# A change to a kernel

A Trainium2 kernel in raw Bass. Each change is traced through the code before it is run; then its result is given, and at the end why.

## The inputs

From the reference program:

~~~python
kernel_name = 'mk_sandwich_d1_jaxref_r8_e04fa8'
_drawn_inputs = setup_inputs
def setup_inputs(seed: int=0):
    np.random.seed(seed)
    _w = jnp.asarray
    def _L0_attn_setup():
        import jax, jax.numpy as jnp
        import numpy as np
        DIM = 256
        HIDDEN = 256
        HEADS = 4
        HD = HIDDEN // HEADS
        EPS = 1e-06
        BATCH = 4
        SEQ = 256
        key = jax.random.key(seed)
        k0, k1, k2, k3 = jax.random.split(key, 4)
        s = 0.02
        x = jax.random.normal(k0, (BATCH, SEQ, DIM), dtype=jnp.float32)
        W_in = jax.random.normal(k1, (HIDDEN, DIM), dtype=jnp.float32) * s
        W_gate = jax.random.normal(k2, (4 * HIDDEN, HIDDEN), dtype=jnp.float32) * s
        b_gate = jnp.zeros((4 * HIDDEN,), dtype=jnp.float32)
        rms_w = jnp.ones((HD,), dtype=jnp.float32)
        W_out = jax.random.normal(k3, (DIM, HIDDEN), dtype=jnp.float32) * s
        return {'x': x, 'W_in': W_in, 'W_gate': W_gate, 'b_gate': b_gate, 'rms_w': rms_w, 'W_out': W_out}
    _L0_attn_in = _L0_attn_setup()
    def _L0_ffn_setup():
        import jax, jax.numpy as jnp
        import numpy as np
        ALPHA = 1.702
        LIMIT = 7.0
        TOP_K = 4
        B, S, H = (1, 128, 256)
        E, D = (16, 256)
        key = jax.random.key(seed)
        ks = jax.random.split(key, 7)
        s = 0.02
        return {'hidden_states': jax.random.normal(ks[0], (B, S, H), dtype=jnp.float32), 'router_weight': jax.random.normal(ks[1], (E, H), dtype=jnp.float32) * s, 'router_bias': jax.random.normal(ks[2], (E,), dtype=jnp.float32) * s, 'gate_up_proj': jax.random.normal(ks[3], (E, H, 2 * D), dtype=jnp.float32) * s, 'gate_up_proj_bias': jax.random.normal(ks[4], (E, 2 * D), dtype=jnp.float32) * s, 'down_proj': jax.random.normal(ks[5], (E, D, H), dtype=jnp.float32) * s, 'down_proj_bias': jax.random.normal(ks[6], (E, H), dtype=jnp.float32) * s}
    _L0_ffn_in = _L0_ffn_setup()
    _d = {'L0_attn_x': _L0_attn_in['x'], 'L0_attn_W_in': _L0_attn_in['W_in'], 'L0_attn_W_gate': _L0_attn_in['W_gate'], 'L0_attn_b_gate': _L0_attn_in['b_gate'], 'L0_attn_rms_w': _L0_attn_in['rms_w'], 'L0_attn_W_out': _L0_attn_in['W_out'], 'L0_ffn_router_weight': _L0_ffn_in['router_weight'], 'L0_ffn_router_bias': _L0_ffn_in['router_bias'], 'L0_ffn_gate_up_proj': _L0_ffn_in['gate_up_proj'], 'L0_ffn_gate_up_proj_bias': _L0_ffn_in['gate_up_proj_bias'], 'L0_ffn_down_proj': _L0_ffn_in['down_proj'], 'L0_ffn_down_proj_bias': _L0_ffn_in['down_proj_bias']}
    _x0 = _d['L0_attn_x']
    _d['L0_attn_x'] = jax.random.normal(jax.random.fold_in(jax.random.key(seed), 1), (16, 256, 256), dtype=_x0.dtype)
    del _x0
    return _d
def setup_inputs(seed=0):
    import zlib
    import numpy as np
    out = dict(_drawn_inputs(seed))
    spreads = {'L0_attn_b_gate': (0.0, 0.1), 'L0_attn_rms_w': (1.0, 0.2)}
    factors = {}
    for name, (base, spread) in spreads.items():
        noise = np.random.default_rng([zlib.crc32(name.encode()), seed]).standard_normal(out[name].shape)
        drawn = base * np.exp(spread * noise) if base else spread * noise
        out[name] = jnp.asarray(drawn.astype(out[name].dtype))
    for name, factor in factors.items():
        out[name] = (out[name] * factor).astype(out[name].dtype)
    return out
~~~

## The kernel

This version passes the check below. Parts that the changes do not touch are left out, as marked.

~~~python
# ... lines 1 to 6 stand in the diff
TOKENS = BATCH * SEQ
HEADS, HD = 4, 64
PAIRS = 2
KT = DIM // P
BLK = 512
BT = BLK // P
NBLK = TOKENS // BLK
NTILE = TOKENS // P
GATES = 4 * DIM
CHUNKS = GATES // P
E, TOPK, FF = 16, 4, 256
ROW = DIM + 2 * E
REGION = TOKENS + P
# ... lines 20 to 30 stand in the diff
PART = 1024
PARTS_GU, PARTS_DN = E * KT * 2 * FF // PART, E * KT * DIM // PART
PARTS = PARTS_GU + PARTS_DN
LATE = 6
AHEAD = 3
EARLY_SPLIT = 8
X_BITS, A_BITS = 11, 9
PER_TURN = 96
C_IDENT, C_HALF, C_IOTA, C_BASE, C_DEST, C_SEL = 0, 128, 130, 146, 162, 178
# ... lines 40 to 47 stand in the diff
    c = np.zeros((P, C_LEN), np.float32)
    p = np.arange(P)
    c[:, C_IDENT:C_IDENT + P] = np.eye(P)
    c[:, C_HALF:C_HALF + 2] = (p[:, None] // HD) == np.arange(2)
    c[:, C_IOTA:C_IOTA + E] = np.arange(E)
    c[:, C_BASE:C_BASE + E] = np.arange(E) * REGION
    c[:, C_DEST:C_DEST + BT * TOPK] = (TOPK * (P * np.arange(BT)[None, :, None] + p[:, None, None])
                                       + np.arange(TOPK)).reshape(P, -1)
    for j in range(BT):
        for q in range(PAIRS):
            for half in range(2):
                lo = C_SEL + (j * PAIRS + q) * P + half * HD
# ... lines 60 to 67 stand in the diff
    for e in range(E):
        for part in range(3):
            b[32 * part + e, B_PICK + e * P:B_PICK + (e + 1) * P] = 1.0
    return c, b
class Link:
    def __init__(self, eng, sem):
        self.eng, self.sem, self.n, self.turn = eng, sem, 0, 0
    def __call__(self, ins, apart=False):
        ins.then_inc(self.sem, 1)
        self.n += 1
        self.eng.wait_ge(self.sem, self.n + self.turn)
        if apart:
            self.eng.nop(nofuse=True)
    def send(self, ins):
        ins.then_inc(self.sem, 1)
        self.n += 1
        return self.n + self.turn
    def wait(self, count):
        self.eng.wait_ge(self.sem, count)
    def start(self, i, per):
        self.turn, self.per, self.first = i * per, per, self.n
    def stop(self, turns):
        assert self.n - self.first == self.per, (self.n - self.first, self.per)
        self.n, self.turn = self.first + self.per * turns, 0
def build(nc, x, w_in, w_gate, b_gate, rms_w, w_out, w_router, b_router, w_gu, b_gu, w_dn, b_dn,
          cst, cstb, out):
    f32, bf16, f16 = mybir.dt.float32, mybir.dt.bfloat16, mybir.dt.float16
    i32, u32 = mybir.dt.int32, mybir.dt.uint32
# ... lines 96 to 98 left out
    ds = bass.ds
    ctx = ExitStack()
    with ctx:
        def sb(name, shape, dt=f32):
# ... lines 103 to 110 stand in the diff
        KB = sb("KB", [P, B_LEN], bf16)
        Wd = sb("Wd", [P, NTILE, E])
        bias_gu = sb("bias_gu", [P, 2 * FF], bf16)
        Bdn = sb("Bdn", [E, DIM])
        tab_row = sb("tab_row", [1, TILES], i32)
        tab_e = sb("tab_e", [1, TILES], i32)
        tab_pad = sb("tab_pad", [1, E], i32)
        small = sb("small", [P, 1024])
        arena = sb("arena", [P, 11552])
        PS = ctx.enter_context(nc.psum_tensor("PS", [P, 8, 512], f32))
        W16 = W[:, :].bitcast(f16)
        KBf = W[:, 0:B_LEN]
        ident = K[:, C_IDENT:C_IDENT + P]
        triB, oneB = KB[:, B_TRI:B_TRI + P], KB[:, B_ONE:B_ONE + P]
        at = [0]
        def cut(n, parts=P):
            lo = at[0]
            at[0] += n
            assert at[0] <= 11552
            return arena[0:parts, lo:lo + n]
        WcT = cut(KT * GATES).rearrange("p (k g) -> p k g", k=KT)
        WoT = cut(PAIRS * DIM).rearrange("p (k g) -> p k g", k=PAIRS)
        WrT = cut(KT * E).rearrange("p (k g) -> p k g", k=KT)
        xn = cut(BT * DIM).rearrange("p (j d) -> p j d", j=BT)
        xT = cut(KT * BLK).rearrange("p (k t) -> p k t", k=KT)
        stage = at[0]
        g_o = [cut(PAIRS * BLK).rearrange("p (k t) -> p k t", k=PAIRS) for _ in range(2)]
        cell = [cut(PAIRS * BLK).rearrange("p (k t) -> p k t", k=PAIRS) for _ in range(2)]
        WgT = arena[:, stage:stage + KT * GATES].rearrange("p (k g) -> p k g", k=KT)
        WiT = arena[:, stage + KT * GATES:stage + KT * GATES + KT * DIM].rearrange("p (k g) -> p k g", k=KT)
# ... lines 141 to 143 left out
        bias_src = arena[:, stage - KT * BLK - BT * DIM:stage - KT * BLK - BT * DIM + 2 * FF]
        spread = [arena[:, stage - KT * BLK - BT * DIM + 2 * FF + n * P:
                        stage - KT * BLK - BT * DIM + 2 * FF + (n + 1) * P] for n in range(2)]
        bias_rest = arena[:, stage + 2 * PART:stage + 3 * PART]
# ... lines 148 to 166 stand in the diff
        yz = [cut(BT * DIM).rearrange("p (j d) -> p j d", j=BT) for _ in range(2)]
        zin = [W[:, n * PART:(n + 1) * PART].rearrange("p (k d) -> p k d", k=TOPK) for n in range(ZIN)]
        zs = [W[:, n * PART:(n + 1) * PART].rearrange("p (u k d) -> p u k d", u=2, k=2)
              for n in range(ZIN, ZIN + ZIN // 2)]
        sat = [0]
        def tiny(n, dt=f32, parts=P):
            lo = sat[0]
            sat[0] += n
            assert sat[0] <= 1024
            v = small[0:parts, lo:lo + n]
            return v if dt == f32 else v.bitcast(dt)
        bG = tiny(CHUNKS)
        rmsw = tiny(1)
        bR = tiny(E)
        mv1 = tiny(NTILE * 2).rearrange("p (j s) -> p j s", s=2)
        r1 = tiny(NTILE)
        nv, na, nb_, ny = tiny(NTILE), tiny(NTILE), tiny(NTILE), tiny(NTILE)
        st2 = tiny(BT * 6).rearrange("p (j s) -> p j s", s=6)
        mv2 = tiny(BT * 2).rearrange("p (j s) -> p j s", s=2)
        mv3 = tiny(BT * 2).rearrange("p (j s) -> p j s", s=2)
        mr1 = tiny(NTILE)
        rs = tiny(BT + BT * HEADS)
        r2, mr2, mr3 = tiny(BT), tiny(BT), tiny(BT)
        rT = tiny(P, parts=BT * HEADS)
        top = tiny(BT * 8).rearrange("p (j s) -> p j s", s=8)
        topi = tiny(BT * 8, u32).rearrange("p (j s) -> p j s", s=8)
        logit = tiny(BT * E).rearrange("p (j s) -> p j s", s=E)
        topf = tiny(BT * TOPK).rearrange("p (j s) -> p j s", s=TOPK)
        wexp = tiny(BT * TOPK).rearrange("p (j s) -> p j s", s=TOPK)
        wsum = tiny(BT)
        dest = tiny(BT * TOPK).rearrange("p (j s) -> p j s", s=TOPK)
        slotf = tiny(BT * TOPK).rearrange("p (j s) -> p j s", s=TOPK)
        slot = [tiny(BT * TOPK, i32) for _ in range(2)]
        nt_col, dl_col, end_col = [tiny(1, parts=E) for _ in range(3)]
        cnt_i = tiny(1, i32, parts=E)
        ssq = tiny(PARTS)
# ... lines 203 to 209 stand in the diff
        chosen = sb("chosen", [P, BT, E], bf16)
        before = sb("before", [P, E], bf16)
        mstep = sb("mstep", [P, E])
        ended = xT[0:E, 0, 0:TILES]
        rowf = xT[0:1, 1, 0:TILES]
        s_const, s_w, s_moe, s_gate = sem("s_const"), sem("s_w"), sem("s_moe"), sem("s_gate")
        s_last = sem("s_last")
        s_late, squared, peak_ready, peak_mm = sem("s_late"), sem("squared"), sem("peak_ready"), sem("peak_mm")
        scale_ready, high_done, low_done = sem("scale_ready"), sem("high_done"), sem("low_done")
        s_x = [sem(f"s_x{b}") for b in range(2)]
        bias_zero, bias_in, bias_done = sem("bias_zero"), sem("bias_in"), sem("bias_done")
# ... lines 221 to 232 left out
        slot_ready = sem("slot_ready")
        rows_sent = [sem(f"rows_sent{b}") for b in range(2)]
        rows_free = sem("rows_free")
        v_link = sem("v_link")
# ... lines 237 to 247 stand in the diff
        zz_ready, zz_free = sem("zz_ready"), sem("zz_free")
        sT_mm, sT_ready = sem("sT_mm"), sem("sT_ready")
        rz_ready, yz_ready, yo_ready = sem("rz_ready"), sem("yz_ready"), sem("yo_ready")
# ... lines 251 to 267 left out
        def experts(eng, first, n):
            _, values = nc.values_load_multi_w_load_instructions(
                tab_e[0:1, ds(first, n)], engines=[eng], min_val=0, max_val=E - 1,
                skip_runtime_bounds_check_because="the table holds counts, capped at the last expert")
            return values
        def tiles(step, name=None):
            known = []
            for j in range(TILES + 3):
                if name and j + 2 >= len(known) and len(known) < TILES:
                    known += experts(name, len(known), min(HELD, TILES - len(known)))
                if name:
                    step(j, known[j] if j < TILES else None, known[j - 3] if j >= 3 else None)
                else:
                    step(j)
        def source(c):
            return W[:, ds((c + AHEAD) * PART, PART)]
        def halves(c, down):
            both = W16[:, ds(c * (2 * PART), 2 * PART)].rearrange("p (e h x) -> p h e x", e=2 if down else 1, h=2)
# ... lines 286 to 289 left out
        def _(sp):
            sp.sem_inc(rows_free, 2)
            sp.sem_inc(low_done, AHEAD)
            sp.sem_inc(squared, 1)
            sp.sem_inc(zz_free, ZIN // 2)
            sp.sem_inc(y2_ready, 2)
            sp.sem_inc(yz_ready, 2)
            def load_x(b):
                sp.dma_start(X[:, BT * b:BT * (b + 1), :], x_v[:, BT * b:BT * (b + 1), :]).then_inc(s_x[b % 2], 16)
            sp.dma_start(WiT, w_in).then_inc(s_gate, 16)
            sp.dma_start(WgT, w_gate).then_inc(s_gate, 16)
            load_x(0)
            sp.dma_start(K[:, :], cst).then_inc(s_const, 16)
            load_x(1)
            sp.dma_start(KBf, cstb).then_inc(s_const, 16)
            sp.dma_start(WoT, w_out).then_inc(s_w, 16)
            sp.dma_start(WrT, w_router).then_inc(s_w, 16)
            sp.dma_start(bG, b_gate).then_inc(s_w, 16)
            sp.dma_start(rmsw, rms_w).then_inc(s_w, 16)
            sp.dma_start(bR, b_router).then_inc(s_w, 16)
            for b in range(2, NBLK):
# ... lines 311 to 316 stand in the diff
                sp.dma_start(W[:, (lo + AHEAD) * PART:(hi + AHEAD) * PART],
                             w[:, (lo - first) * PART:(hi - first) * PART]).then_inc(done, 16)
            for c in range(0, PARTS - LATE, 2):
                load_weights(c, c + 2, s_moe)
            sp.wait_ge(bias_zero, 1)
            for part in range(3):
                sp.dma_start(bias_src[32 * part:32 * part + E, :], b_gu).then_inc(bias_in, 16)
            sp.wait_ge(y_mm, NBLK)
            for c in range(PARTS - LATE, PARTS - 2, 2):
                load_weights(c, c + 2, s_late)
            sp.wait_ge(log_mm, NBLK)
            load_weights(PARTS - 2, PARTS, s_last)
            sp.wait_ge(tab_ready, 1)
            pad = K[:, C_PAD:C_PAD + ROW]
# ... lines 331 to 347 stand in the diff
            z_v = expert_out[0:ZROWS, :].rearrange("(n p k) d -> n p k d", p=P, k=TOPK)
            def load_z(n, u):
                sp.dma_start(zin[u], z_v[ds(n, 1), :, :, :].rearrange("n p k d -> (n p) k d")).then_inc(z_in[u], 16)
            for u in range(ZIN):
                load_z(u, u)
            with sp.Fori(1, NTILE // ZIN) as i:
                for u in range(ZIN):
                    sp.wait_ge(zs_ready, ZIN * i + (u + 1 - ZIN))
                    load_z(ZIN * i + u, u)
            sp.wait_ge(out_sent, 16 * NBLK)
        @block.tensor
        def _(pe):
            mm = nc.tensor.matmul
            pe.wait_ge(s_gate, 16 * 2)
            for n in range(2):
                for m in range(KT):
                    for k in range(KT):
                        last = mm(PS[:, 2 * n + m, :], WiT[:, k, m * P:(m + 1) * P],
                                  WgT[:, k, n * 512:(n + 1) * 512], start=(k == 0), stop=(k == KT - 1))
                    last.then_inc(wc_mm, 1)
            def transposes_x(t):
                pe.wait_ge(xn_ready, t + 1)
                for k in range(KT):
                    for j in range(BT):
                        last = nc.tensor.transpose(PS[:, k, j * P:(j + 1) * P], xn[:, j, k * P:(k + 1) * P], ident)
                    last.then_inc(xT_mm, 1)
            def gates(t, c, first):
                if first or c >= 2:
                    pe.wait_ge(gate_act, 8 * t + (c - 1))
                for k in range(KT):
                    if c == 0:
                        pe.wait_ge(xT_ready, 2 * t + (k + 1))
                    last = mm(PS[:, 2 + c % 2, :], WcT[:, k, c * P:(c + 1) * P], xT[:, k, :],
# ... lines 381 to 389 left out
            def rms_transpose(t):
                pe.wait_ge(rms_ready, t + 1)
                nc.tensor.transpose(PS[0:BT * HEADS, 6, P:2 * P], rs[:, BT:BT + BT * HEADS], ident).then_inc(rT_mm, 1)
# ... lines 393 to 435 left out
            def peaks(which):
                pe.wait_ge(peak_ready, which + 1)
                nc.tensor.transpose(PS[:, 2, which * P:(which + 1) * P], spread[which], ident).then_inc(peak_mm, 1)
# ... lines 439 to 462 left out
            pe.wait_ge(s_const, 32)
# ... lines 464 to 470 left out
            mm(PS[0:E, 1, 0:1], before[:, :], KB[:, B_ONE:B_ONE + 1], start=True, stop=True).then_inc(cnt_mm, 1)
            pe.wait_ge(nt_ready, 1)
            mm(PS[0:E, 2, 0:1], K[0:E, C_TRI16:C_TRI16 + E], nt_col, start=True, stop=True).then_inc(end_mm, 1)
            pe.wait_ge(cmp_ready, 1)
            mm(PS[0:1, 3, 0:TILES], K[0:E, C_TRI16 + E - 1:C_TRI16 + E], ended, start=True, stop=True)
            mm(PS[0:1, 4, 0:TILES], dl_col, ended, start=True, stop=True).then_inc(tab_mm, 1)
            pe.wait_ge(tab_ready, 1)
            peaks(1)
            pe.wait_ge(bias_done, 1)
            pe.wait_ge(low_done, PARTS + AHEAD)
            def tile_transposes(j):
                pe.wait_ge(xg_in[j % UN], 16 * (j // UN + 1))
# ... lines 483 to 486 left out
            def gate_up(j, e):
# ... lines 488 to 497 left out
                last.then_inc(gu_mm, 1)
            def act_transposes(j):
                pe.wait_ge(act_ready, j + 1)
# ... lines 501 to 504 left out
            def down(j, e):
                pe.wait_ge(y2_ready, j + 1)
                pe.wait_ge(ah_ready, j + 1)
                pe.wait_ge(al_ready, j + 1)
                acc = PS[:, 6 + j % 2, 0:DIM]
                w = W16[:, ds(e * PART + PARTS_GU * 2 * PART, PART)]
                for k in range(KT):
                    hi, lo = [w[:, h * PART // 2 + k * DIM:h * PART // 2 + (k + 1) * DIM] for h in range(2)]
                    mm(acc, ah[j % 2][:, k, :], hi, start=(k == 0), stop=False)
                    mm(acc, ah[j % 2][:, k, :], lo, start=False, stop=False)
                    last = mm(acc, al[j % 2][:, k, :], hi, start=False, stop=(k == KT - 1))
                last.then_inc(y2_mm, 1)
            def tile_step(j, new, old):
                if j == 0:
                    tile_transposes(0)
                if j + 1 < TILES:
                    tile_transposes(j + 1)
                if j >= 2 and j - 2 < TILES:
                    act_transposes(j - 2)
                if j >= 3:
                    down(j - 3, old)
                if j < TILES:
                    gate_up(j, new)
            tiles(tile_step, mybir.EngineType.PE)
            def transpose_weights(g, b):
                pe.wait_ge(ws_ready, g + 1)
                for u in range(BT):
                    last = nc.tensor.transpose(PS[0:E, b, u * P:(u + 1) * P], ws[b][:, u, :], ident)
                last.then_inc(sT_mm, 1)
            def combine(g, b, more=True):
                pe.wait_ge(sT_ready, g + 1)
                pe.wait_ge(yz_ready, g + 1)
                for h in range(2):
                    for u in range(2):
                        mm(PS[:, 2 + 2 * b + h, u * DIM:(u + 1) * DIM], sT[b][:, (2 * h + u) * P:(2 * h + u + 1) * P],
                           Bdn[:, :], start=(u == 0), stop=False)
                if more:
# ... lines 542 to 548 stand in the diff
                    combine(2 * i + b, b)
            combine(NBLK - 2, 0)
            combine(NBLK - 1, 1, False)
        @block.scalar
        def _(act):
# ... lines 554 to 563 left out
            def gate_chunk(t, c, s0):
                kind, q = c // 2, c % 2
# ... lines 566 to 572 left out
                nc.scalar.activation((g_c, g_i, g_f, g_o[s0 % 2])[kind][:, q, :], PS[:, 2 + c % 2, :],
                                     ACT.Exp if kind == 1 else ACT.Tanh, bias=bG[:, c:c + 1],
                                     scale=1.0 if kind < 2 else 0.5).then_inc(gate_act, 1)
                if c == 5:
                    act.wait_ge(gate_act, 8 * t + 6)
                    copy(g_f, g_f, bias=0.5, scale=0.5).then_inc(f_ready, 1)
            def norm_x(t):
                for j in range(BT):
                    n = ds(BT * t + j, 1)
# ... lines 582 to 592 left out
            def square(t, par, later):
# ... lines 594 to 596 left out
                nc.scalar.activation(csq, cell[par], ACT.Square).then_inc(csq_ready, 1)
# ... lines 598 to 600 left out
            def tanh_c(t):
                act.wait_ge(cn_ready, t + 1)
                nc.scalar.activation(cn, cn, ACT.Tanh, scale=rmsw).then_inc(tanh_ready, 1)
# ... lines 604 to 616 left out
            def squares(c):
                act.wait_ge(squared, c + 1)
                nc.scalar.activation(junk, source(c), ACT.Square, accum_out=ssq[:, ds(c, 1)]).then_inc(squared, 1)
            def high(c, down):
                act.wait_ge(low_done, c + 1)
                hi, lo = halves(c, down)
                nc.scalar.activation(hi, source(c).rearrange("p (e x) -> p e x", e=2 if down else 1), ACT.Copy,
                                     scale=w_scale[down]).then_inc(high_done, 1)
            def step(s, s0, i=None):
# ... lines 626 to 630 left out
                for c in range(CHUNKS):
# ... lines 632 to 637 left out
                    if c == CHUNKS - 1 and s0 == NBLK:
                        act.wait_ge(scale_ready, 1)
# ... lines 640 to 664 left out
                    if i is not None and c == 4:
# ... lines 666 to 683 left out
            act.wait_ge(scale_ready, 2)
# ... lines 685 to 687 left out
            def evac_tile(j):
                act.wait_ge(tr_mm, j + 1)
                copy(xh[j % 2], PS[:, j % 2, 0:DIM].rearrange("p (k t) -> p k t", k=KT),
                     scale=float(2 ** X_BITS)).then_inc(xh_ready, 1)
            def tile_step(j):
                if j == 0:
                    evac_tile(0)
# ... lines 695 to 709 stand in the diff
                    copy(yb[u], PS[:, 6 + (j + 1) % 2, 0:DIM], scale=wgt[u]).then_inc(y2_ready, 1)
            tiles(tile_step)
            def store(g):
                act.wait_ge(yo_ready, g + 1)
                act.dma_start(out_v[:, ds(BT * g, BT), :], X[:, ds(BT * g, BT), :]).then_inc(out_sent, 16)
            def stage_weights(g, b):
                copy(ws[b], Wd[:, ds(BT * g, BT), :]).then_inc(ws_ready, 1)
# ... lines 717 to 721 left out
            for g in range(NBLK + 2):
# ... lines 723 to 727 left out
                if g >= 2:
                    act.wait_ge(rz_ready, g - 1)
                    for u in range(BT):
                        last = nc.scalar.activation(
                            yz[b][:, u, :], PS[:, 2 + 2 * b + u // 2, (u % 2) * DIM:(u % 2 + 1) * DIM],
                            ACT.Identity, bias=mr2[:, u:u + 1], scale=r2[:, u:u + 1])
# ... lines 734 to 738 left out
        def _(pool):
            def wait(s, n):
                pool.wait_ge(s, n)
                if not isinstance(n, int):
                    pool.nop(nofuse=True)
            def scatter(t):
# ... lines 745 to 747 left out
                for jk in range(BT * TOPK):
# ... lines 749 to 751 left out
                    idx = slot[b][:, jk:jk + 1].bitcast(u32)
                    pool.indirect_dma_start(routed, bass.IndirectOffsetOnAxis(ap=idx, axis=0),
                                            rows[b][:, jk // TOPK, :], None).then_inc(rows_sent[lane], 16)
                for lane in range(2):
                    pool.wait_ge(rows_sent[lane], 16 * per * (t + 1))
# ... lines 757 to 784 stand in the diff
                    wait(zz_free, (ZIN // 2) * i + (u // 2 + 1))
                pool.tensor_tensor(zs[u // 2][:, u % 2], zin[u][:, 0:2, :], zin[u][:, 2:4, :], ALU.add).then_inc(zs_ready, 1)
            with pool.Fori(0, NTILE // ZIN) as i:
# ... lines 788 to 790 left out
        def _(dve):
            v = nc.vector
            L = Link(dve, v_link)
            def newton(w, o, last=None):
                a, b, y, s = na[:, 0:w], nb_[:, 0:w], ny[:, 0:w], nv[:, 0:w]
                L(v.tensor_scalar(a.bitcast(i32), s.bitcast(i32), 1, None, ALU.logical_shift_right))
                L(v.tensor_scalar(y.bitcast(i32), a.bitcast(i32), -1.0, MAGIC, ALU.mult, ALU.add))
                for n in range(3):
                    L(v.tensor_tensor(a, y, y, ALU.mult))
                    L(v.scalar_tensor_tensor(b, a, -0.5, s, ALU.mult, ALU.mult))
                    (last if last and n == 2 else L)(
                        v.scalar_tensor_tensor(y if n < 2 else o, b, 1.5, y, ALU.add, ALU.mult))
            v.memset(before[:, :], 0.0).then_inc(before_ready, 1)
            def stats_x(place):
                for j in range(BT):
                    last = v.bn_stats(st2[:, j, :], X[:, ds(place + j, 1), :].rearrange("p n d -> p (n d)"))
# ... lines 807 to 810 left out
                L(v.tensor_copy(mv1[:, ds(place, BT), :], mv2))
            def norms_x(lo, hi):
                L(v.tensor_scalar(nv[:, 0:hi - lo], mv1[:, lo:hi, 1], LN_EPS, None, ALU.add))
                newton(hi - lo, r1[:, lo:hi])
                v.scalar_tensor_tensor(mr1[:, lo:hi], mv1[:, lo:hi, 0], -1.0, r1[:, lo:hi], ALU.mult,
                                       ALU.mult).then_inc(r1_ready, 1)
# ... lines 817 to 820 left out
            v.tensor_scalar(bG[:, 4:8], bG[:, 4:8], 0.5, None, ALU.mult).then_inc(half_b, 1)
            dve.wait_ge(s_const, 32)
# ... lines 823 to 859 left out
            def block_norms(t, mid, old):
# ... lines 861 to 872 left out
                if old:
                    v.scalar_tensor_tensor(mr3, mv3[:, :, 0], -1.0, rs[:, 0:BT], ALU.mult, ALU.mult).then_inc(r3_ready, 1)
# ... lines 875 to 877 left out
            def y_norm(done=r2_ready):
# ... lines 879 to 881 left out
                L.wait(n)
                n = L.send(v.tensor_scalar(y.bitcast(i32), a.bitcast(i32), -1.0, MAGIC, ALU.mult, ALU.add))
                for turn in range(3):
                    yield
                    L.wait(n)
                    n = L.send(v.tensor_tensor(a, y, y, ALU.mult))
                    yield
                    L.wait(n)
                    n = L.send(v.scalar_tensor_tensor(b, a, -0.5, x, ALU.mult, ALU.mult))
                    yield
                    L.wait(n)
                    n = L.send(v.scalar_tensor_tensor(r2 if turn == 2 else y, b, 1.5, y, ALU.add, ALU.mult))
                yield
                L.wait(n)
                v.scalar_tensor_tensor(mr2, mv2[:, :, 0], -1.0, r2, ALU.mult, ALU.mult).then_inc(done, 1)
            def scale_cell(t, par):
                dve.wait_ge(rb_mm, t + 1)
                v.tensor_tensor(cn, cell[par], PS[:, 4:6, :], ALU.mult).then_inc(cn_ready, 1)
            def hidden(t, par):
                dve.wait_ge(tanh_ready, t + 1)
                v.scalar_tensor_tensor(hT, g_o[par], 1.0, cn, ALU.add, ALU.mult).then_inc(h_ready, 1)
            JK = [P, BT, TOPK, E]
            def choose(t, par):
                dve.wait_ge(log_mm, t + 1)
                L(v.tensor_tensor(logit, PS[:, 7, 0:BT * E].rearrange("p (j e) -> p j e", e=E),
                                  bR.unsqueeze(1).to_broadcast([P, BT, E]), ALU.add), True)
# ... lines 908 to 913 left out
                v.tensor_tensor(wexp, top[:, :, 0:TOPK], top[:, :, 0:1].to_broadcast([P, BT, TOPK]),
                                ALU.subtract).then_inc(wdiff, 1)
                L(v.tensor_copy(topf, topi[:, :, 0:TOPK]))
                L(v.tensor_tensor(oh[:, :, :, :], K[:, C_IOTA:C_IOTA + E].unsqueeze(1).unsqueeze(1).to_broadcast(JK),
                                  topf.unsqueeze(3).to_broadcast(JK), ALU.is_equal))
                with nc.allow_low_precision("counts up to four are exact in bfloat16"):
                    v.tensor_reduce(chosen[:, :, :], oh[:, :, :, :].rearrange("p j k e -> p j e k"), AX,
                                    ALU.add).then_inc(chosen_ready, 1)
            def row_tails(t, par):
                def product(src):
                    return L.send(v.tensor_tensor(prod[:, :, :, :], oh[:, :, :, :], src.unsqueeze(3).to_broadcast(JK),
                                                  ALU.mult))
                def total(o):
                    return L.send(v.tensor_reduce(o, prod[:, :, :, :].rearrange("p j k e -> p j e k"), AX, ALU.add))
                Wb = Wd[:, ds(BT * t, BT), :]
                n = product(dest)
                dve.wait_ge(wexp_ready, t + 1)
# ... lines 931 to 937 stand in the diff
                L.send(v.tensor_scalar(dest, dest, float(TOPK * BLK), None, ALU.add))
                n = L.send(v.tensor_tensor(wexp, wexp, wsum.unsqueeze(2).to_broadcast([P, BT, TOPK]), ALU.mult))
                yield
                L.wait(n)
                n = product(wexp)
                yield
                L.wait(n)
# ... lines 945 to 951 stand in the diff
                dve.wait_ge(rank_mm, t + 1)
                L(v.tensor_tensor(slot_e[:, :, :], PS[:, 7, 256:256 + BT * E].rearrange("p (j e) -> p j e", e=E),
                                  K[:, C_BASE:C_BASE + E].unsqueeze(1).to_broadcast([P, BT, E]), ALU.add))
                L(v.tensor_tensor(prod[:, :, :, :], oh[:, :, :, :],
                                  slot_e[:, :, :].unsqueeze(2).to_broadcast(JK), ALU.mult))
                L(v.tensor_reduce(slotf, prod[:, :, :, :], AX, ALU.add))
                v.tensor_copy(slot[par].rearrange("p (j k) -> p j k", k=TOPK), slotf).then_inc(slot_ready, 1)
                L(v.tensor_reduce(mstep[:, :], chosen[:, :, :].rearrange("p j e -> p e j"), AX, ALU.add))
                v.tensor_tensor(before[:, :], before[:, :], mstep[:, :], ALU.add).then_inc(before_ready, 1)
            def alternate(one, other):
                chains = [one, other]
# ... lines 963 to 966 left out
            def scales(which):
# ... lines 968 to 970 left out
                v.tensor_copy(spread[which], peak.to_broadcast([P, P])).then_inc(peak_ready, 1)
                dve.wait_ge(peak_mm, which + 1)
                L(v.tensor_reduce(peak_all, PS[:, 2, which * P:(which + 1) * P], AX, ALU.max))
# ... lines 974 to 979 stand in the diff
                    power(w_scale[0], -1, 205)
# ... lines 981 to 991 stand in the diff
                dve.nop(nofuse=True)
                hi, lo = halves(c, down)
                v.scalar_tensor_tensor(lo, source(c).rearrange("p (e x) -> p e x", e=2 if down else 1), w_scale[down],
                                       hi, ALU.mult, ALU.subtract).then_inc(low_done, 1)
# ... lines 996 to 1002 stand in the diff
                yield L(v.tensor_copy(mid_part, rest))
                yield L(v.tensor_tensor(rest, rest, mid_part, ALU.subtract))
                yield v.tensor_copy(bias_gu[64:96, :], rest[64:96, :]).then_inc(bias_done, 1)
            def step(s, s0, i=None):
# ... lines 1007 to 1018 left out
                if s0 == NBLK:
                    dve.wait_ge(xT_mm, KT * NBLK)
                    v.memset(bias_src, 0.0).then_inc(bias_zero, 1)
# ... lines 1022 to 1047 left out
            L(v.tensor_tensor(tab_pad[:, :], PS[0:1, 0, 0:E], K[0:1, C_BASE:C_BASE + E], ALU.add))
            L(v.tensor_scalar(cnt_i, PS[0:E, 1, 0:1], float(P - 1), None, ALU.add))
            L(v.tensor_scalar(cnt_i, cnt_i, 7, None, ALU.logical_shift_right))
            L(v.tensor_copy(nt_col, cnt_i))
            v.tensor_scalar(dl_col, nt_col, -float(P), float(REGION), ALU.mult, ALU.add).then_inc(nt_ready, 1)
            low(EARLY_SPLIT - 2, 0)
            dve.wait_ge(end_mm, 1)
            L(v.tensor_copy(end_col, PS[0:E, 2, 0:1]))
            v.tensor_scalar(ended, K[0:E, C_TILE:C_TILE + TILES], end_col, None, ALU.is_ge).then_inc(cmp_ready, 1)
            low(EARLY_SPLIT - 1, 0)
# ... lines 1058 to 1064 stand in the diff
            for c in range(EARLY_SPLIT, PARTS_GU):
                low(c, 0)
                next(parts, None)
            with dve.Fori(0, PARTS_DN // 4) as i:
                for n in range(PARTS_GU, PARTS_GU + 4):
                    low(4 * i + n, 1)
            def x_low(j):
                dve.wait_ge(xh_ready, j + 1)
                v.scalar_tensor_tensor(xl[j % 2], PS[:, j % 2, 0:DIM].rearrange("p (k t) -> p k t", k=KT),
                                       float(2 ** X_BITS), xh[j % 2], ALU.mult, ALU.subtract).then_inc(xl_ready, 1)
            def a_low(j):
                dve.wait_ge(ah_ready, j + 1)
                v.scalar_tensor_tensor(al[j % 2], PS[:, 4 + j % 2, 0:FF].rearrange("p (k t) -> p k t", k=KT),
                                       act_scale, ah[j % 2], ALU.mult, ALU.subtract).then_inc(al_ready, 1)
            def tile_step(j):
                b = j % 2
# ... lines 1081 to 1096 stand in the diff
            def sum_pairs(g, b, h):
                dve.wait_ge(zs_ready, BT * g + (2 * h + 2))
                dve.nop(nofuse=True)
                dve.wait_ge(zz_free, 2 * g + (h + 3))
                v.tensor_tensor(zz[h], zs[2 * b + h][:, :, 0, :], zs[2 * b + h][:, :, 1, :],
                                ALU.add).then_inc(zz_ready, 1)
            def add_z(g, b):
                dve.wait_ge(yz_ready, g + 3)
                for u in range(BT):
                    Xu = X[:, ds(BT * g + u, 1), :]
                    last = v.tensor_tensor(Xu, Xu, yz[b][:, u:u + 1, :], ALU.add)
                    if u < BT - 1:
                        yield
                last.then_inc(yo_ready, 1)
            def group(g, b, first=False, last=False):
                def rest():
                    if not last:
                        for h in range(2):
                            sum_pairs(g + 1, 1 - b, h)
                            yield
                    if not first:
                        yield from add_z(g - 1, 1 - b)
                dve.wait_ge(zz_free, 2 * g + 6)
                stats(lambda j: PS[:, 2 + 2 * b + j // 2, (j % 2) * DIM:(j % 2 + 1) * DIM], mv2, LN_EPS)
# ... lines 1121 to 1131 left out
def kernel(**inputs):
# ... lines 1133 to 1143 left out
    arrays = {
# ... lines 1145 to 1148 left out
        "rms_w": np.ascontiguousarray(np.tile(a["L0_attn_rms_w"], 2).reshape(P, 1)),
# ... lines 1150 to 1166 left out
~~~

## The check

Each version is built for the chip and then run in the instruction-level simulator with its race detector on. The run must end, and the outputs must be finite and agree with the reference within bounds. A version can fail by a data race, a semaphore race, a deadlock, NaN or inf, wrong values, a read of memory that it has not written, or a refusal by the build. The simulator fills memory that was never written with NaN and refuses most reads of bytes that still belong to an earlier tile. The race detector takes semaphore waits and drains, with what follows from them, as order. Queue order serves between TensorE's matmuls and transposes, except in the row-tile case below; on another engine it does not order a compute instruction's write after an earlier compute instruction's read, whatever the distance. It also counts as data races, when nothing orders them, two engines on one PSUM bank and 32-partition quadrant, reads included; two matmuls from different row tiles of one tiling mode into one bank and quadrant; and two Pool instructions in which different Q7 cores both read or both write the same 16 partitions, the cores being counted from each operand's start partition. A wait on an engine's compute instruction covers its earlier compute instructions. Most reads of SBUF or PSUM bytes last written under another tensor's name are refused, padding included.

## Change 1, to the kernel above

~~~diff
--- before.py
+++ after.py
@@ -1,6 +1,7 @@
 import concourse.bass as bass
 from concourse import mybir
 from contextlib import ExitStack
+import math
 import numpy as np
 P = 128
 BATCH, SEQ, DIM = 16, 256, 256
@@ -20,11 +21,14 @@
 PAD0 = E * REGION
 ZROWS = TOKENS * TOPK
 TILES = -(-(ZROWS + E * (P - 1)) // P)
-UN = 6
+UN = 8
 TURNS = -(-TILES // UN)
 TILES = TURNS * UN
 HELD = 16
+SPARE = TILES - ZROWS // P
 LIMIT, ALPHA = 7.0, 1.702
+GLU_TOP = LIMIT * (1.0 + math.tanh(LIMIT * ALPHA / 2))
+EXP_LOW = 40
 LN_EPS, RMS_EPS = 1e-5, 1e-6
 MAGIC = float(0x5F3759DF)
 ZIN = 8
@@ -40,8 +44,8 @@
 C_TILE = C_SEL + 8 * P
 C_TRI16 = C_TILE + TILES
 C_PAD = C_TRI16 + E
-C_DUMP = C_PAD + ROW
-C_LEN = C_DUMP + UN
+C_SPARE = C_PAD + ROW
+C_LEN = C_SPARE + 2 * SPARE
 B_TRI, B_ONE, B_PICK = 0, 128, 256
 B_LEN = B_PICK + E * P
 def constants():
@@ -60,8 +64,8 @@
                 c[j * HEADS + 2 * q + half, lo:lo + HD] = 1.0
     c[:, C_TILE:C_TILE + TILES] = np.arange(TILES)
     c[:E, C_TRI16:C_TRI16 + E] = np.arange(E)[:, None] <= np.arange(E)
-    c[:, C_PAD + DIM:C_PAD + DIM + E] = 2 * ZROWS
-    c[:, C_DUMP:C_DUMP + UN] = ZROWS + P * np.arange(UN) + p[:, None]
+    c.view(np.int32)[:, C_PAD + DIM:C_PAD + ROW:2] = ZROWS + P * np.arange(E) + p[:, None]
+    c.view(np.int32)[:, C_SPARE:C_LEN:2] = ZROWS + P * (E + np.arange(SPARE)) + p[:, None]
     b = np.zeros((P, B_LEN), np.float32)
     b[:, B_TRI:B_TRI + P] = p[:, None] < p
     b[:, B_ONE:B_ONE + P] = 1.0
@@ -103,8 +107,8 @@
             return ctx.enter_context(nc.sbuf_tensor(name, shape, dt))
         def sem(name):
             return ctx.enter_context(nc.semaphore(name))
-        routed = nc.dram_tensor("routed", [PAD0 + P, ROW], f32, kind="Internal").ap()
-        expert_out = nc.dram_tensor("expert_out", [ZROWS + UN * P, DIM], f32, kind="Internal").ap()
+        routed = nc.dram_tensor("routed", [PAD0 + SPARE * P, ROW], f32, kind="Internal").ap()
+        expert_out = nc.dram_tensor("expert_out", [ZROWS + (E + SPARE) * P, DIM], f32, kind="Internal").ap()
         X = sb("X", [P, NTILE, DIM])
         W = sb("W", [P, (PARTS + AHEAD) * PART])
         K = sb("K", [P, C_LEN])
@@ -148,19 +152,18 @@
         junk = cut(PART // 2).bitcast(bf16)
         rows = [cut(BT * ROW).rearrange("p (j d) -> p j d", j=BT) for _ in range(2)]
         at[0] = 0
-        xg = [cut(ROW) for _ in range(UN)]
+        xg = [cut(DIM) for _ in range(UN)]
+        meta = [cut(2) for _ in range(UN)]
+        identY = cut(P)
         xh, xl, ah, al = [[cut(DIM // 2).bitcast(f16).rearrange("p (k t) -> p k t", k=KT) for _ in range(2)]
                           for _ in range(4)]
-        gate = [cut(FF) for _ in range(2)]
         up = [cut(FF) for _ in range(2)]
         sg = [cut(FF) for _ in range(2)]
         glu = [cut(FF) for _ in range(2)]
         act_ = [cut(FF) for _ in range(2)]
         yb = [cut(DIM) for _ in range(UN)]
-        dst = [cut(1).bitcast(u32) for _ in range(UN)]
-        dstf = [cut(1) for _ in range(UN)]
-        wgt = [cut(1) for _ in range(UN)]
-        wraw = [cut(1) for _ in range(UN)]
+        dst = [m[:, 0:1].bitcast(u32) for m in meta]
+        wgt = [m[:, 1:2] for m in meta]
         zz = [cut(2 * DIM).rearrange("p (u d) -> p u d", u=2) for _ in range(2)]
         sT = [cut(BT * P, E) for _ in range(2)]
         ws = [cut(BT * E).rearrange("p (j e) -> p j e", j=BT) for _ in range(2)]
@@ -203,7 +206,7 @@
         peak, peak_all, expo = tiny(1), tiny(1), tiny(1, i32)
         w_scale = [tiny(1), tiny(1)]
         gu_one, gu_inv, act_scale, y_inv = tiny(1), tiny(1), tiny(1), tiny(1)
-        gu_hi, gu_lo = tiny(1), tiny(1)
+        gu_hi, gu_lo, glu_hi, tanh_scale = tiny(1), tiny(1), tiny(1), tiny(1)
         oh = sb("oh", [P, BT, TOPK, E])
         prod = sb("prod", [P, BT, TOPK, E])
         slot_e = sb("slot_e", [P, BT, E])
@@ -237,11 +240,12 @@
         cnt_mm, nt_ready, end_mm, cmp_ready = sem("cnt_mm"), sem("nt_ready"), sem("end_mm"), sem("cmp_ready")
         tab_mm, tab_ready, pad_sent = sem("tab_mm"), sem("tab_ready"), sem("pad_sent")
         xg_in = [sem(f"xg_in{u}") for u in range(UN)]
+        meta_in = [sem(f"meta_in{u}") for u in range(UN)]
+        identY_ready = sem("identY_ready")
         tr_mm, xh_ready, xl_ready, gu_mm = sem("tr_mm"), sem("xh_ready"), sem("xl_ready"), sem("gu_mm")
-        gate_ready, sg_ready, act_ready = sem("gate_ready"), sem("sg_ready"), sem("act_ready")
+        sg_ready, act_ready = sem("sg_ready"), sem("act_ready")
         aT_mm, ah_ready, al_ready, y2_mm = sem("aT_mm"), sem("ah_ready"), sem("al_ready"), sem("y2_mm")
         y2_ready = sem("y2_ready")
-        dst_copied, dst_ready = sem("dst_copied"), sem("dst_ready")
         y_sent = [sem(f"y_sent{u}") for u in range(UN)]
         z_in = [sem(f"z_in{u}") for u in range(ZIN)]
         zs_ready = sem("zs_ready")
@@ -311,6 +315,10 @@
                 sp.wait_ge(s_x[b % 2], 16 * (b // 2))
                 load_x(b)
             sp.dma_start(Bdn[:, :], b_dn).then_inc(s_moe, 16)
+            sp.wait_ge(s_const, 32)
+            spare = routed[PAD0:PAD0 + SPARE * P, :].rearrange("(k p) d -> p k d", p=P)
+            sp.dma_start(spare[:, :, 0:ROW - 2], K[:, C_PAD:C_PAD + ROW - 2].unsqueeze(1).to_broadcast([P, SPARE, ROW - 2])).then_inc(pad_sent, 16)
+            sp.dma_start(spare[:, :, ROW - 2:ROW], K[:, C_SPARE:C_LEN].rearrange("p (k d) -> p k d", d=2)).then_inc(pad_sent, 16)
             sp.wait_ge(kb_ready, 1)
             def load_weights(lo, hi, done):
                 w, first = (w_gu, 0) if lo < PARTS_GU else (w_dn, PARTS_GU)
@@ -331,17 +339,19 @@
             for e in range(E):
                 first = sp.value_load(tab_pad[0:1, e:e + 1], min_val=e * REGION, max_val=e * REGION + TOKENS)
                 sp.dma_start(routed[ds(first, P), :], pad).then_inc(pad_sent, 16)
-            sp.dma_start(routed[PAD0:PAD0 + P, :], pad).then_inc(pad_sent, 16)
-            sp.wait_ge(pad_sent, 16 * (E + 1))
+            sp.wait_ge(pad_sent, 16 * (E + 2))
             for b in range(2):
                 sp.wait_ge(rows_sent[b], 16 * BT * TOPK * NBLK // 2)
             def load_tile(j, u):
-                r = sp.value_load(tab_row[0:1, j:j + 1], min_val=0, max_val=PAD0)
-                sp.dma_start(xg[u], routed[ds(r, P), :]).then_inc(xg_in[u], 16)
-            for j in range(TILES):
+                r = sp.value_load(tab_row[0:1, j:j + 1], min_val=0, max_val=PAD0 + (SPARE - 1) * P)
+                e = sp.value_load(tab_e[0:1, j:j + 1], min_val=0, max_val=E - 1)
                 if j >= UN:
                     sp.wait_ge(tr_mm, j + 1 - UN)
-                    sp.wait_ge(dst_ready, j + 1 - UN)
+                sp.dma_start(xg[u], routed[ds(r, P), 0:DIM]).then_inc(xg_in[u], 16)
+                if j >= UN:
+                    sp.wait_ge(y_sent[u], 16 * (j // UN))
+                sp.dma_start(meta[u], routed[ds(r, P), ds(e * 2 + DIM, 2)]).then_inc(meta_in[u], 16)
+            for j in range(TILES):
                 load_tile(j, j % UN)
             for u in range(UN):
                 sp.wait_ge(y_sent[u], 16 * TURNS)
@@ -542,7 +552,8 @@
                     transpose_weights(g + 1, 1 - b)
                 for h in range(2):
                     pe.wait_ge(zz_ready, 2 * g + (h + 1))
-                    mm(PS[:, 2 + 2 * b + h, :], ident, zz[h], start=False, stop=True).then_inc(zz_free, 1)
+                    mm(PS[:, 2 + 2 * b + h, :], identY, zz[h], start=False, stop=True).then_inc(zz_free, 1)
+            pe.wait_ge(identY_ready, 1)
             transpose_weights(0, 0)
             with pe.Fori(0, NBLK // 2 - 1) as i:
                 for b in range(2):
@@ -695,15 +706,16 @@
                 if j + 1 < TILES:
                     evac_tile(j + 1)
                 if 0 <= j - 1 < TILES:
-                    act.wait_ge(gate_ready, j)
-                    nc.scalar.activation(sg[(j + 1) % 2], gate[(j + 1) % 2], ACT.Tanh, scale=ALPHA / 2).then_inc(sg_ready, 1)
+                    act.wait_ge(gu_mm, j)
+                    nc.scalar.activation(sg[(j + 1) % 2], PS[:, 2 + (j + 1) % 2, 0:FF], ACT.Tanh,
+                                         scale=tanh_scale).then_inc(sg_ready, 1)
                 if 0 <= j - 2 < TILES:
                     act.wait_ge(aT_mm, j - 1)
                     copy(ah[j % 2], PS[:, 4 + j % 2, 0:FF].rearrange("p (k t) -> p k t", k=KT),
                          scale=act_scale).then_inc(ah_ready, 1)
                 if j >= 3:
                     u = (j - 3) % UN
-                    act.wait_ge(dst_ready, j - 2)
+                    act.wait_ge(meta_in[u], 16 * ((j - 3) // UN + 1))
                     if j - 3 >= UN:
                         act.wait_ge(y_sent[u], 16 * ((j - 3) // UN))
                     act.wait_ge(y2_mm, j - 2)
@@ -757,28 +769,12 @@
                 pool.sem_inc(rows_free, 1)
             for t in range(NBLK):
                 scatter(t)
-            pool.wait_ge(tab_ready, 1)
-            def tile_step(j, e, _):
-                if j >= 2 and j - 2 < TILES:
-                    u = (j - 2) % UN
-                    wait(y2_ready, j + 1)
-                    pool.indirect_dma_start(expert_out, bass.IndirectOffsetOnAxis(ap=dst[u], axis=0),
-                                            yb[u], None).then_inc(y_sent[u], 16)
-                if j < TILES:
-                    u = j % UN
-                    turn = j // UN
-                    if turn:
-                        wait(y_sent[u], 16 * turn)
-                    wait(xg_in[u], 16 + 16 * turn)
-                    pool.tensor_copy(wraw[u], xg[u][:, ds(e + (DIM + E), 1)])
-                    pool.tensor_copy(dstf[u], xg[u][:, ds(e + DIM, 1)]).then_inc(dst_copied, 1)
-                    wait(dst_copied, j + 1)
-                    pool.tensor_scalar(wgt[u], wraw[u], y_inv, None, ALU.mult)
-                    pool.tensor_scalar(dst[u], dstf[u], K[:, C_DUMP + u:C_DUMP + u + 1], None,
-                                       ALU.min).then_inc(dst_ready, 1)
-            pool.wait_ge(scale_ready, 2)
-            pool.wait_ge(bias_done, 1)
-            tiles(tile_step, mybir.EngineType.Pool)
+            for j in range(TILES):
+                u = j % UN
+                pool.wait_ge(meta_in[u], 16 * (j // UN + 1))
+                pool.wait_ge(y2_ready, j + 3)
+                pool.indirect_dma_start(expert_out, bass.IndirectOffsetOnAxis(ap=dst[u], axis=0),
+                                        yb[u], None).then_inc(y_sent[u], 16)
             def pair_sums(n, u, i):
                 wait(z_in[u], 16 * i + 16)
                 if u % 2 == 0:
@@ -931,7 +927,9 @@
                 m = L.send(v.tensor_reduce(wsum, wexp, AX, ALU.add))
                 yield
                 L.wait(m)
-                total(rows[par][:, :, DIM:DIM + E])
+                tails = rows[par][:, :, DIM:ROW].rearrange("p j (e two) -> p j e two", two=2)
+                with nc.allow_low_precision("one row number below 2^24 is the only term"):
+                    total(tails[:, :, :, 0].bitcast(i32))
                 m = L.send(v.reciprocal(wsum, wsum))
                 yield
                 L.wait(m)
@@ -945,7 +943,7 @@
                 n = total(Wb)
                 yield
                 L.wait(n)
-                n = L.send(v.tensor_scalar(rows[par][:, :, DIM + E:ROW], Wb, 0.5, None, ALU.mult))
+                n = L.send(v.tensor_scalar(tails[:, :, :, 1], Wb, 0.5, None, ALU.mult))
                 yield
                 L.wait(n)
             def slots(t, par):
@@ -974,6 +972,7 @@
                 L(v.tensor_scalar(expo, peak_all.bitcast(i32), 23, None, ALU.logical_shift_right))
                 L(v.tensor_scalar(expo, expo, 1, None, ALU.add))
                 L(v.tensor_scalar(expo, expo, 1, None, ALU.logical_shift_right))
+                L(v.tensor_scalar(expo, expo, EXP_LOW, None, ALU.max))
                 def power(o, sign, exponent):
                     return v.tensor_scalar(o.bitcast(i32), expo, sign * 2.0 ** 23, exponent * 2.0 ** 23, ALU.mult, ALU.add)
                 if which == 0:
@@ -981,11 +980,15 @@
                     power(gu_inv, 1, 49 - X_BITS)
                     power(act_scale, 1, 49 - X_BITS + A_BITS)
                     L(power(gu_one, -1, 205 + X_BITS))
-                    v.tensor_scalar(gu_lo, gu_one, -LIMIT, None, ALU.mult)
-                    L(v.tensor_scalar(gu_hi, gu_one, LIMIT, None, ALU.mult))
+                    v.tensor_scalar(gu_lo, gu_one, 1.0 - LIMIT, None, ALU.mult)
+                    v.tensor_scalar(glu_hi, gu_one, GLU_TOP, None, ALU.mult)
+                    v.tensor_scalar(tanh_scale, gu_inv, ALPHA / 2, None, ALU.mult)
+                    v.tensor_tensor(act_scale, act_scale, gu_inv, ALU.mult)
+                    L(v.tensor_scalar(gu_hi, gu_one, 1.0 + LIMIT, None, ALU.mult))
                 else:
                     power(w_scale[1], -1, 205)
                     L(power(y_inv, 1, 49 - A_BITS))
+                    v.tensor_scalar(identY, ident, y_inv, None, ALU.mult).then_inc(identY_ready, 1)
                 dve.sem_inc(scale_ready, 1)
             def low(c, down):
                 dve.wait_ge(high_done, c + 1)
@@ -996,7 +999,8 @@
             def bias_parts():
                 rest, mid_part = bias_rest[:, 0:2 * FF], bias_rest[:, 2 * FF:3 * FF].bitcast(bf16)
                 dve.wait_ge(bias_in, 48)
-                yield L(v.tensor_scalar(bias_src[:, :], bias_src[:, :], gu_one, None, ALU.mult))
+                yield L(v.tensor_scalar(bias_src[:, 0:FF], bias_src[:, 0:FF], gu_one, None, ALU.mult))
+                yield L(v.tensor_scalar(bias_src[:, FF:2 * FF], bias_src[:, FF:2 * FF], 1.0, gu_one, ALU.add, ALU.mult))
                 yield L(v.tensor_copy(bias_gu[:, :], bias_src[:, :]))
                 yield L(v.tensor_tensor(rest, bias_src[:, :], bias_gu[:, :], ALU.subtract))
                 v.tensor_copy(bias_gu[32:64, :], rest[32:64, :])
@@ -1058,7 +1062,7 @@
             dve.wait_ge(tab_mm, 1)
             L(v.scalar_tensor_tensor(rowf, K[0:1, C_TILE:C_TILE + TILES], float(P), PS[0:1, 4, 0:TILES],
                                      ALU.mult, ALU.add))
-            L(v.tensor_scalar(tab_row[:, :], rowf, float(PAD0), None, ALU.min))
+            L(v.tensor_scalar(tab_row[:, :], rowf, float(PAD0 + (SPARE - 1) * P), None, ALU.min))
             v.tensor_scalar(tab_e[:, :], PS[0:1, 3, 0:TILES], float(E - 1), None, ALU.min).then_inc(tab_ready, 1)
             scales(1)
             parts = bias_parts()
@@ -1081,16 +1085,13 @@
                 if j == 0:
                     x_low(0)
                     x_low(1)
-                if j < TILES:
-                    dve.wait_ge(gu_mm, j + 1)
-                    v.tensor_scalar(gate[b], PS[:, 2 + b, 0:FF], gu_inv, LIMIT, ALU.mult, ALU.min).then_inc(gate_ready, 1)
-                    L.send(v.tensor_scalar(up[b], PS[:, 2 + b, FF:2 * FF], gu_hi, gu_lo, ALU.min, ALU.max))
                 if j + 2 < TILES:
                     x_low(j + 2)
                 if j < TILES:
                     dve.wait_ge(sg_ready, j + 1)
-                    L(v.scalar_tensor_tensor(glu[b], sg[b], 1.0, gate[b], ALU.add, ALU.mult))
-                    v.scalar_tensor_tensor(act_[b], up[b], gu_one, glu[b], ALU.add, ALU.mult).then_inc(act_ready, 1)
+                    L.send(v.tensor_scalar(up[b], PS[:, 2 + b, FF:2 * FF], gu_hi, gu_lo, ALU.min, ALU.max))
+                    L(v.scalar_tensor_tensor(glu[b], sg[b], 1.0, PS[:, 2 + b, 0:FF], ALU.add, ALU.mult))
+                    v.scalar_tensor_tensor(act_[b], glu[b], glu_hi, up[b], ALU.min, ALU.mult).then_inc(act_ready, 1)
                 if 0 <= j - 1 < TILES:
                     a_low(j - 1)
             tiles(tile_step)
~~~

### Trace

1. Hunks in order.
   - UN goes from 6 to 8. SPARE, GLU_TOP and EXP_LOW are new.
   - K gains spare (row number, weight) pairs in place of C_DUMP. Row numbers in the pad are now int32 bits.
   - `routed` and `expert_out` grow.
   - The arena views are recut: `xg` is 256 wide, `meta` and `identY` are added, `gate` is dropped.
   - `glu_hi` and `tanh_scale` are new. Semaphores `meta_in` and `identY_ready` are added; `gate_ready`, `dst_copied` and `dst_ready` are removed.
   - SP writes the spare rows early and loads `xg` and `meta` separately.
   - The combine matmul uses `identY`. The ACT Tanh reads PSUM bank 2+b. Pool only scatters.
   - Row tails are interleaved. Scales, bias and the DVE tile step are reworked.

2. Constants. TILES = ceil(18416/128) = 144, and with UN=8 TURNS=18, so TILES stays 144. SPARE = 144-128 = 16. C_PAD=1362, C_SPARE=1650, C_LEN=1682. The slice C_PAD+DIM to C_PAD+ROW by 2 holds 16 values, and C_SPARE to C_LEN by 2 holds 16. Both shapes match.

3. SBUF bytes per partition.
   - X 32768, W 27·4096=110592, K 6728, KB 4608, Wd 2048.
   - bias_gu 1024, Bdn 1024, tables 576+576+64, small 4096, arena 46208.
   - oh and prod 2048, slot_e 256, chosen 128, before 32, mstep 64.
   - The total is 212840, against 208 KiB = 212992. Rounding each tensor to 64 bytes adds 56 for K and 32 for `before`, giving 212928. It fits narrowly.

4. Arena cuts.
   - xg 0–2048, meta to 2064, identY to 2192, xh/xl/ah/al to 3216.
   - up, sg, glu, act_ to 5264; yb to 7312; zz to 8336; sT to 9360; ws to 9488; yz to 11536.
   - The limit is 11552, so the assertion holds. `small` gains two words; its total is far below 1024 on the printed cuts.

5. Do the moved views hit live data?
   - meta and identY lie over WoT (2048–2560). SP has waited `y_mm` NBLK and `tab_ready`. DVE writes identY in `scales(1)`, after `tab_mm`, whose matmul follows all projection matmuls on PE.
   - xh to al overlay bias_src (2592–3104) and spread[0]. Their writers follow `tr_mm`, and PE passes `bias_done` and `peaks(1)` before its first tile.
   - yb[5] to yb[7] and zz overlay bias_rest (6688–7712). yb comes after `y2_mm`, so after `bias_done` too.
   - ws and yz overlay rows. Their ACT writes descend from tiles loaded after SP's `rows_sent` waits.

6. Row table. Past the last expert, rowf = PAD0 + 128·(j - total). The total is at least 128, so the offset is at most 15·128, which equals the new cap. tab_e is 15 there, so meta reads columns 286 and 287, exactly the two that the second spare DMA writes. The first spare DMA writes 0–285. pad_sent receives 16+2 DMAs, and the wait is 16·18. K is complete, since SP waits `s_const` 32 first.

7. Destinations. Padding of expert e goes to ZROWS+128e+p and spare k to ZROWS+128(16+k)+p. All are distinct and end at ZROWS+4096, the new size. Each expert has at most one partial tile. A real row holds its number at DIM+2e, and only rows that chose e lie in e's region. Padding weights are 0.0.

8. Tail writes. `total(tails[:, :, :, 0].bitcast(i32))` reduces fp32 products with one nonzero term below 16384 and converts on output, within the low-precision allowance. The bitcast keeps the element size. The following `L.wait(m)` on the reciprocal covers the reduce before `product(wexp)` reuses prod. Link counts are unchanged there.

9. SP ring, j=8, u=0. The wait `tr_mm` ≥ 1 frees xg[0]. The wait `y_sent[0]` ≥ 16 means tile 0's scatter landed. That scatter followed `y2_ready` 3, which ACT raised after reading wgt[0]; so dst and wgt are both free. At j=143, u=7, the waits are `tr_mm` 136 and `y_sent[7]` 272. Could SP starve PE? down(j-8) runs in step j-5 and needs transposes only up to j-4, already loaded because SP is at j. No cycle forms.

10. Semaphore reuse. The next `meta_in[u]` increment follows `y_sent[u]`, whose DMA followed both Pool's and ACT's waits on meta_in. The next `y_sent[u]` increment follows ACT's wait (through y2_ready) and SP's wait (through meta_in). Pool waits y2_ready j+3; SP preloads 2, so tile j is done.

11. PSUM bank 2+b. ACT waits `gu_mm` j for tile j-1, reads, and raises sg_ready. DVE reads `up` and `glu` only after `sg_ready`, so the engines do not share the bank. PE's gate_up(j) comes after act_transposes(j-2), which waits act_ready j-1; that follows both DVE reads. Lines 488–497 are left out but are not needed for this. The glu instruction has one PSUM tensor input, as the Trainium skill's PSUM page demands.

12. DVE reuse. `up` is sent, then L(glu) waits past it before act_. Rewriting up[b] or glu[b] two tiles later follows sg_ready, from gu_mm, from PE's wait on act_ready for the older tile. act_[b] is read by transposes ahead of that same gu_mm. Each closes.

13. Arithmetic. (1+tanh)·g clamped at GLU_TOP equals the form with g clamped at 7, as it rises for large g. The up bias gains 1 and the clamp becomes [-6, 8], matching up+1. With expo near 63, gu_one=2^26 and act_scale = 2^-17·2^-26 = 2^-43, which turns 2^52-scaled products into 2^9-scaled ones. EXP_LOW leaves 63 alone. y_inv moves from the weight into identY, an exact power of two; identY_ready is waited before combine.

14. Bias. Unused partitions now hold gu_one in the up half, but B_PICK is zero on them and the values are finite. The generator yields 7 times; the loop from 8 to 15 calls next 8 times, so bias_done is raised.

15. Scales. act_scale and gu_inv are covered by L on gu_one before their product, and L on gu_hi covers tanh_scale before `scale_ready`. y_inv is linked before identY reads it.

16. Weighing. No fault was found. The riskiest new access is the reload of meta[u], closed by `sp.wait_ge(y_sent[u], 16 * (j // UN))`; the tight SBUF sum and the doubly dynamic DRAM slice leave some build risk. The forecast is a pass.

Verdict before the run: it passes the check (chance of passing: 83 in 100).

### Result

The version was refused by the build.

~~~text
AssertionError: ran out of SBUF while allocating tensor mstep (dt.float32[128, 16]); need 64B, have 32B (base=229312, top=229344)
  line 1165, in kernel: build(nc, *args, out)
  line 215, in build: mstep = sb("mstep", [P, E])
  line 107, in sb: return ctx.enter_context(nc.sbuf_tensor(name, shape, dt))
~~~

## Trying a fix

Step 3 already did the sum that fails, but took 212992 bytes as the limit. The message gives mstep base=229312 and top=229344, so it has 32B where [128, 16] float32 needs 64B. `C_LEN = C_SPARE + 2 * SPARE` widens K from 6624 to 6728 bytes. `slot_e` can use the slack in `small`.

~~~diff
--- before.py
+++ after.py
@@ -210,5 +210,5 @@
         oh = sb("oh", [P, BT, TOPK, E])
         prod = sb("prod", [P, BT, TOPK, E])
-        slot_e = sb("slot_e", [P, BT, E])
+        slot_e = tiny(BT * E).rearrange("p (j e) -> p j e", e=E)
         chosen = sb("chosen", [P, BT, E], bf16)
         before = sb("before", [P, E], bf16)
~~~

The printed `tiny` cuts come to 750 words with the new scales; `slot_e` adds 64, giving 814 of 1024. Its own 256 bytes are freed, so mstep should start near 229056, below 229344. The view keeps shape, dtype and DVE-only use in its printed lines, and its words are separate, so no ordering changes. What remains is risk hidden by the refusal: the int32 reduce output, the doubly dynamic meta load on SP, and the unprinted lines. Chance of passing: 84 in 100.

The patched version passed the check.

The run confirms that moving `slot_e` into `small` removes the shortfall, and that the int32 reduce and the meta load on SP, named as risks, pass the check; it was not run on a chip. The patch cures the fault for the check and keeps the whole change. It gives up only 64 spare words of `small`. Moving `mstep` there would be another place to mend.

## Why change 1 failed

The rule is that the allocator's top decides, and it comes from the message: it lies 32 bytes below 224 KiB. The Trainium skill's SBUF page gives 224 KiB less 16 KiB of scratch, "≈208 KiB". The 104 bytes added to `K` become 128 once rounded to 32 or to 64 bytes. Before the change, 160 bytes were therefore left where `mstep` starts, enough for its 64.

On a chip. The build refuses this version, so no program exists and nothing reaches a chip.

The trace in hindsight. Step 3 went wrong. It added up all the tensors whose allocation is printed, and its raw sum of 212840 bytes is correct for them. It then rounded to 212928 and closed with "It fits narrowly", 64 bytes under its limit.

Two things were assumed: that exactly 208 KiB is usable, though the skill page writes "≈208 KiB", and that nothing else is reserved or padded. Step 3's rounded sum before `mstep` is 212864, which leaves 16448 bytes below the base in the message, 64 more than the 16 KiB scratch. The top is 32 bytes lower than assumed. Together these 96 bytes turn a margin of 64 into a shortfall of 32. What holds the extra 64 is not shown.

The printed code did show that `K` grew from 1656 to 1682 words. Comparing that growth with a margin of tens of bytes would have lowered the confidence.

Step 16 named the "tight SBUF sum" as a build risk yet gave a pass. The arena recount in step 4 holds, and its remark that `small` is far below 1024 words is what the patched version relies on.

To carry over. When a change lengthens or adds a tensor in an SBUF that is nearly full, take the growth after rounding and treat a computed margin that small as undecided, since the 208 KiB figure is approximate and the allocator's top can lie lower.
